# A change to a kernel

A Trainium2 kernel in raw Bass. Each change is traced through the code before it is run; then its result is given, and at the end why.

## The inputs

From the reference program:

~~~python
kernel_name = 'mk_prb_d1_jaxref_r8_eb7d6d'
~~~

The reference program's inputs, by name, type and shape:

~~~text
L0_attn_x: float32 [4, 1024, 128]
L0_attn_norm_g: float32 [128]
L0_attn_norm_b: float32 [128]
L0_attn_qw: float32 [128, 128]
L0_attn_kw: float32 [128, 128]
L0_attn_vw: float32 [128, 128]
L0_attn_ow: float32 [128, 128]
L0_attn_ob: float32 [128]
L0_attn_ffn_norm_g: float32 [128]
L0_attn_ffn_norm_b: float32 [128]
L0_attn_w1: float32 [256, 128]
L0_attn_b1: float32 [256]
L0_attn_w2: float32 [128, 256]
L0_attn_b2: float32 [128]
L0_ffn_wqkv: float32 [2, 128, 1536]
L0_ffn_q_scale: float32 [2, 64]
L0_ffn_k_scale: float32 [2, 64]
L0_ffn_wo: float32 [2, 512, 128]
L0_ffn_ln_g: float32 [2, 128]
L0_ffn_ln_b: float32 [2, 128]
L0_ffn_w1: float32 [2, 128, 682]
L0_ffn_b1: float32 [2, 682]
L0_ffn_w2: float32 [2, 341, 128]
L0_ffn_b2: float32 [2, 128]
~~~

## The kernel

This version passes the check below. Parts that the changes do not touch are left out, as marked.

~~~python
from contextlib import ExitStack
import concourse.bass as bass
import numpy as np
from concourse import mybir
F32 = mybir.dt.float32
BF16 = mybir.dt.bfloat16
ALU = mybir.AluOpType
ACT = mybir.ActivationFunctionType
AX = mybir.AxisListType
P = 128
NB = 4
T = 1024
NT = T // P
D = 128
RH, RD = 16, 8
BL = 32
NBL = P // BL
NG = 4
DEPTH = 2
H, DH = 8, 64
INNER = H * DH
WIN = 64
HID = int(D * 4 * 2 / 3)
CHUNKS = [(0, 128), (128, 128), (256, HID - 256)]
NC = len(CHUNKS)
EPS = 1e-5
MASKED = -1e30
C_ID, C_GRP, C_GQ, C_GK, C_BD, C_VM, C_CAUSAL = 0, 128, 256, 384, 512, 640, 768
# ... lines 29 to 31 left out
def constants():
# ... lines 33 to 48 left out
    half = np.arange(0, DH, 2, dtype=f)
# ... lines 50 to 58 left out
    cos, sin = np.cos(fr), np.sin(fr) * sign
# ... lines 60 to 62 left out
    before = (i[:WIN, None] <= i[None, :WIN])
# ... lines 64 to 71 left out
def need(eng, sem, value):
    if isinstance(value, int) and value <= 0:
        return
    eng.wait_ge(sem, value)
def program(nc, a, out):
    with ExitStack() as ctx:
        def sb(name, shape, dt=F32):
            return ctx.enter_context(nc.sbuf_tensor(name, shape, dt))
        def sem(name):
            return ctx.enter_context(nc.semaphore(name))
        cst = sb("cst", [P, C_END])
        ident = cst[:, C_ID:C_ID + P]
# ... lines 84 to 92 left out
        hidden = sb("hidden", [P, NC * NB * P])
# ... lines 94 to 101 left out
        w1 = sb("w1", [P, DEPTH, 2 * HID])
        w2 = sb("w2", [P, DEPTH, NC, D])
        b1c = sb("b1c", [P, DEPTH, 2, NC])
        b1e = sb("b1e", [P, DEPTH, 2, NC])
# ... lines 106 to 110 left out
        aT = sb("aT", [P, 8, P])
        x = sb("x", [P, NB, NT, D])
        x1T = x[:, :, :, :].rearrange("p b t d -> p b (t d)")
# ... lines 114 to 130 left out
        rn = sb("rn", [P, 2, 2 * H])
        m1 = sb("m1", [P, 2, 2 * INNER])
        m2 = sb("m2", [P, 2, 2 * INNER])
        qkn = sb("qkn", [P, 2, 2 * INNER])
        xn = m1[:, :, 0:NB * D].rearrange("p u (b d) -> p u b d", b=NB)
        qT = sb("qT", [P, 4, P])
# ... lines 137 to 152 left out
        hnT = sb("hnT", [P, NB * P])
        gg = sb("gg", [P, 2, NB * P])
        hf = hidden[:, :].rearrange("p (k n) -> p k n", k=NC)
# ... lines 156 to 162 left out
        aqkT = sb("aqkT", [P, 2, 2, P])
        araw = pr[:, :, :, :].rearrange("p u h n -> p (u h) n")[:, 0:8, :]
        state = sb("state", [P, NB, P])
        vx = m2[:, 0, :].rearrange("p (u c n) -> p u c n", u=2, c=NBL)
# ... lines 167 to 174 stand in the diff
        xs = sb("xs", [P, NB, D])
        osb = aqkT[:, :, :, :].rearrange("p u g n -> p (u g) n")
        pQK = ctx.enter_context(nc.psum_tensor("pQK", [P, 1024], F32))
        pV = ctx.enter_context(nc.psum_tensor("pV", [P, 512], F32))
# ... lines 179 to 184 stand in the diff
        memset_done, mask_done = sem("memset_done"), sem("mask_done")
        xst_done, agg_done, st_done, var_done, rstd_done, xn_done, xnt_mm, xnt_ev, cs_done = (
            sem(n) for n in ("xst_done", "agg_done", "st_done", "var_done", "rstd_done", "xn_done", "xnt_mm", "xnt_ev", "cs_done"))
        awt_mm, awt_ev, be_mm, be_done, w1g_done, rope_done = (
            sem(n) for n in ("awt_mm", "awt_ev", "be_mm", "be_done", "w1g_done", "rope_done"))
        gn = [{n: sem(f"gn{k}_{n}") for n in ("agg", "dve", "mm", "var", "rs", "done")} for k in range(2)]
        LS = {n: sem(n) for n in (
            "carried", "v_kept", "h_ready", "qk_mm", "v_mm", "sq_done", "ss_done", "mul_done", "max_ss", "rn_done", "add_done",
            "qkn_done", "t_mm", "t_ev", "v_ev", "s_mm", "mx_done", "sub_done", "exp_done",
# ... lines 194 to 196 left out
        A = {n: sem(f"a_{n}") for n in (
            "xa", "xa4", "qkv_mm", "sqq", "v", "floor", "rs", "qk", "t_mm", "t_ev", "vx_mm", "vx", "kx", "qx", "st_mm", "sm",
            "kv_mm", "kvm", "before", "y_mm", "yt", "state", "ow_mm", "x1", "cs")}
        G = {n: sem(f"g_{n}") for n in ("xa", "w1_mm", "silu", "w2_mm", "att", "fin", "fin_mm", "xs", "osb", "out")}
# ... lines 201 to 209 left out
        def step_count(step):
            return NT * step[0] + step[1]
        def count(step, b):
            return NB * step_count(step) + b
# ... lines 214 to 217 left out
        def at(new, old, k):
            step = new if k >= 0 else old
            return (step, k % NB, count(step, k % NB)) if step else None
# ... lines 221 to 233 left out
        def _(sp):
# ... lines 235 to 237 left out
            for l in range(DEPTH):
# ... lines 239 to 242 left out
                sp.dma_start(w2[0:CHUNKS[2][1], l, 2, :], a["L0_ffn_w2"][l, 2 * P:HID, :]).then_inc(w_ld, 16)
            sp.dma_start(xs[:, :, :], x_steps[0]).then_inc(G["xs"], 16)
            sp.wait_ge(G["osb"], 1)
            sp.dma_start(out_steps[0], osb[:, :, :]).then_inc(G["out"], 16)
            with sp.Fori(1, NT) as t:
                sp.wait_ge(G["out"], 16 * t)
                sp.dma_start(xs[:, :, :], x_steps[t]).then_inc(G["xs"], 16)
                sp.wait_ge(G["osb"], t + 1)
                sp.dma_start(out_steps[t], osb[:, :, :]).then_inc(G["out"], 16)
            sp.wait_ge(G["out"], 16 * NT)
        def pool_slot(eng, new, old, k):
            S = LS
            if old and k == 0 and not is_start(old):
                need_apart(eng, S["hs"], 2 * step_count(old))
                if is_first(old):
                    eng.memset(xr[:, :, 0:1], 0.0).then_inc(S["xr_carried"], 1)
                else:
# ... lines 260 to 271 stand in the diff
                eng.tensor_scalar(lvar[:, :], lmv[:, :, 1], EPS, None, ALU.add).then_inc(S["ln_eps"], 1)
# ... lines 273 to 287 stand in the diff
            eng.tensor_scalar(ars[:, b % 2, :], ass[:, b % 2, :], 1e-24, None, ALU.max).then_inc(A["floor"], 1)
            eng.wait_ge(A["floor"], n + 1)
            eng.tensor_tensor(ars[:, b % 2, :], ars[:, b % 2, :], half_neg[:, 0:2], ALU.pow).then_inc(A["rs"], 1)
        def pool_retention(eng, t):
            for b in range(NB):
# ... lines 293 to 298 stand in the diff
            eng.wait_ge(A["t_ev"], n + 1)
            need(eng, A["st_mm"], n - 1)
            eng.tensor_tensor(kx[:, b % 2, :, :, :],
                              aqkT[:, b % 2, 1, :].rearrange("p (c n) -> p c n", c=NBL).unsqueeze(2).broadcast_to(shape),
                              place_mask.unsqueeze(1).unsqueeze(3).broadcast_to(shape), ALU.mult).then_inc(A["kx"], 1)
            need(eng, A["y_mm"], n - 1)
            eng.tensor_tensor(qx[:, b % 2, :, :, :],
                              aqkT[:, b % 2, 0, :].rearrange("p (c n) -> p c n", c=NBL).unsqueeze(2).broadcast_to(shape),
                              group_mask.unsqueeze(1).unsqueeze(3).broadcast_to(shape), ALU.mult).then_inc(A["qx"], 1)
# ... lines 308 to 312 left out
        def _(eng):
            eng.memset(half_neg[:, :], -0.5).then_inc(memset_done, 1)
            eng.memset(state[:, :, :], 0.0).then_inc(memset_done, 1)
# ... lines 316 to 347 left out
        def act_shift(eng, step, b):
            src = xnT if step[0] == 0 else x2T
            need(eng, LS["qk_mm"], count(step, b) - 3)
            for rows, back in ((slice(0, 64), 0), (slice(64, P), 1)):
                eng.activation(hT[rows, b, :], src[rows, b, bass.ds(step[1] * P + 1 - back, P)],
                               ACT.Copy).then_inc(LS["h_ready"], 1)
        def act_slot(eng, new, old, ff, k):
            S = LS
            if new:
                n = count(new, k)
                if k == 0:
                    if new[0] == 1:
                        eng.wait_ge(S["x2_done"], new[1] + 1)
# ... lines 361 to 363 left out
                if not is_start(new):
                    need(eng, S["o_mm"], n - 3)
                    eng.activation(vmix[k][64:P, :, 0:DH], vown[k][64:P, :, 0:DH], ACT.Copy).then_inc(S["v_kept"], 1)
                    eng.activation(kT[k][:, :, P:P + WIN], kT[k][:, :, WIN:P], ACT.Copy).then_inc(S["carried"], 1)
# ... lines 368 to 378 stand in the diff
                    eng.wait_ge(S["v_kept"], n - 3)
# ... lines 380 to 409 stand in the diff
                eng.wait_ge(S["xr_done"], count(old, NB - 1) + 1)
# ... lines 411 to 416 stand in the diff
        def act_output(eng, step, b):
            if step:
                eng.wait_ge(LS["ot_mm"], count(step, b) + 1)
                eng.activation(oT[:, :, :], pM[:, :].rearrange("p (c n) -> p c n", c=4), ACT.Copy).then_inc(LS["ot_ev"], 1)
        def act_gelu(eng, step):
            S, l, ct = LS, step[0], step_count(step)
            for k, (lo, m) in enumerate(CHUNKS):
# ... lines 424 to 430 stand in the diff
            n = 4 * t + b
            if b == 0:
                eng.wait_ge(A["xa"], 4 * t + 4)
            need(eng, A["vx_mm"], n - 1)
            eng.activation(xa4[:, b % 2, :, :, :],
                           xa[:, b, :].rearrange("p (c n) -> p c n", c=NBL).unsqueeze(2).broadcast_to(
                               [P, NBL, NG, BL]), ACT.Copy).then_inc(A["xa4"], 1)
            eng.wait_ge(A["qkv_mm"], n + 1)
            need(eng, A["rs"], n - 1)
# ... lines 440 to 444 left out
            eng.activation(av[:, b % 2, :], pV[:, 2 * P:3 * P], ACT.Copy).then_inc(A["v"], 1)
        def act_retention(eng, t):
            for k in range(NB + 1):
                if k < NB:
                    n = 4 * t + k
                    eng.wait_ge(A["t_mm"], n + 1)
                    need(eng, A["qx"], n - 1)
                    eng.activation(aqkT[:, k % 2, :, :], pS[:, 0:256].rearrange("p (g n) -> p g n", g=2),
                                   ACT.Copy).then_inc(A["t_ev"], 1)
                if k + 1 < NB:
                    act_retention_project(eng, t, k + 1)
                if k > 0:
                    b = k - 1
                    eng.wait_ge(A["y_mm"], 4 * t + b + 1)
# ... lines 459 to 465 stand in the diff
                eng.wait_ge(G["w1_mm"], 2 * t + j + 1)
                eng.activation(afh[:, j, :], pQK[:, j * 512:(j + 1) * 512], ACT.Silu, bias=c("b1a", j)).then_inc(G["silu"], 1)
        @block.scalar
        def _(eng):
            eng.dma_start(cst[:, :], a["k_cst"]).then_inc(cst_ld, 16)
            eng.dma_start(mask32[:, :, :], a["k_mask"]).then_inc(cst_ld, 16)
            for k, n in enumerate(("qw", "kw", "vw", "ow")):
# ... lines 473 to 487 left out
            with nc.allow_non_contiguous_dma(reason="one value per partition"):
                for l in range(DEPTH):
                    for s in range(2):
                        row = a["L0_ffn_b1"][l, s * HID:(s + 1) * HID]
                        eng.dma_start(b1c[:, l, s, 0:2], row[0:256].rearrange("(c p) -> p c", p=P)).then_inc(col_ld, 16)
                        eng.dma_start(b1c[0:HID - 256, l, s, 2:3], row[256:HID].rearrange("(p o) -> p o", o=1)).then_inc(col_ld, 16)
            for g in range(2):
                eng.wait_ge(awt_mm, g + 1)
                eng.activation(aT[:, 4 * g:4 * g + 4, :], pT[:, 512 * g:512 * g + 512].rearrange("p (k n) -> p k n", k=4),
                               ACT.Copy).then_inc(awt_ev, 1)
            eng.wait_ge(memset_done, 3)
            with eng.Fori(0, NT) as t:
                eng.wait_ge(xnt_mm, t + 1)
                eng.activation(xnT[:, :, bass.ds(t * P + 1, P)], pM[:, :].rearrange("p (b n) -> p b n", b=NB),
                               ACT.Copy).then_inc(xnt_ev, 1)
# ... lines 503 to 505 left out
            def body(new, old, ff):
                for k in range(NB):
                    act_slot(eng, new, old, ff, k)
# ... lines 509 to 515 stand in the diff
            cos = rope[l][:, t, 0:2, :].unsqueeze(2).broadcast_to([P, 2, H, DH])
            sin = rope[l][:, t, 2:4, :].rearrange("p g (s d) -> p g s d", s=2).unsqueeze(2).broadcast_to([P, 2, H, 2, 32])
            eng.wait_ge(S["sq_done"], n + 1)
# ... lines 519 to 532 stand in the diff
            sc = pS[:, :].rearrange("p (h n) -> p h n", h=H)
            eng.tensor_reduce(mx[:, :], sc, AX.X, ALU.max).then_inc(S["mx_done"], 1)
            eng.wait_ge(S["mx_done"], n + 1)
            eng.tensor_tensor(pr[:, b % 2, :, :], sc, mx[:, :].unsqueeze(2).broadcast_to([P, H, P]),
                              ALU.subtract).then_inc(S["sub_done"], 1)
        def dve_output(eng, n):
            S = LS
            po = pS[:, :].rearrange("p (g z) -> p g z", g=2)[:, :, 0:4 * (DH + 1)].rearrange("p g (h d) -> p g h d", h=4)
            eng.wait_ge(S["o_mm"], n + 1)
            eng.reciprocal(rec[:, :, :], po[:, :, :, DH]).then_inc(S["rec_done"], 1)
            eng.wait_ge(S["rec_done"], n + 1)
            eng.tensor_tensor(o[:, :].rearrange("p (c g d) -> p g c d", g=2, d=DH), po[:, :, :, 0:DH],
                              rec[:, :, :].unsqueeze(3).broadcast_to([P, 2, 4, DH]), ALU.mult).then_inc(S["o_done"], 1)
        def dve_residual(eng, step, b):
            S, (l, t), n = LS, step, count(step, b)
            src = xnT if l == 0 else x2T
            eng.wait_ge(S["wo_mm"], n + 1)
            if not is_start(step):
                eng.wait_ge(S["xr_carried"], step_count(step))
            eng.tensor_tensor(xr[:, b, 1:1 + P], pM[:, 0:P], src[:, b, bass.ds(t * P + 1, P)],
                              ALU.add).then_inc(S["xr_done"], 1)
        def dve_slot(eng, new, old, ff, k):
# ... lines 555 to 578 stand in the diff
                dve_ln(eng, old)
        def dve_ln(eng, step):
            S, ct = LS, step_count(step)
            eng.wait_ge(S["ln_mm"], ct + 1)
            for b in range(NB):
                eng.bn_stats(lbst[:, b, :], pM[:, b * D:(b + 1) * D]).then_inc(S["ln_bst"], 1)
            need_apart(eng, S["ln_bst"], NB * ct + NB)
            for b in range(NB):
                eng.bn_aggr(lmv[:, b, :], lbst[:, b, :]).then_inc(S["ln_st"], 1)
        def dve_ln_apply(eng, step):
            S, ct = LS, step_count(step)
            eng.wait_ge(S["ln_rs"], ct + 1)
# ... lines 591 to 603 stand in the diff
                                     in1=xr[:, :, 1:1 + P], op0=ALU.add, op1=ALU.add).then_inc(S["x2_done"], 1)
        def dve_retention_in(eng, t):
            need(eng, A["qkv_mm"], 4 * t)
            for b in range(NB):
                eng.tensor_scalar(xa[:, b, :], xnT[:, b, bass.ds(t * P + 1, P)], gsc[0][:, b:b + 1], gsh[0][:, b:b + 1],
                                  ALU.mult, ALU.add).then_inc(A["xa"], 1)
        def dve_retention_qk(eng, t, b):
            n = 4 * t + b
            eng.wait_ge(A["rs"], n + 1)
            eng.wait_ge(A["v"], n + 1)
            need(eng, A["kv_mm"], n - 1)
            for g, dec in enumerate((decay_q, decay_k)):
                eng.scalar_tensor_tensor(out=aqk[:, b % 2, g, :], in0=pV[:, g * P:(g + 1) * P],
# ... lines 617 to 623 stand in the diff
                    eng.wait_ge(A["vx_mm"], n + 1)
                    need(eng, A["y_mm"], n - 1)
                    eng.tensor_tensor(vx[:, k % 2, :, :], pT[:, 0:512].rearrange("p (c n) -> p c n", c=NBL),
                                      value_mask.unsqueeze(1).broadcast_to([P, NBL, P]), ALU.mult).then_inc(A["vx"], 1)
                    eng.wait_ge(A["kv_mm"], n + 1)
                    need(eng, A["state"], n - 1)
                    eng.tensor_tensor(before[:, k % 2, :, :], pQK[:, 512:1024].rearrange("p (c n) -> p c n", c=NBL),
                                      same_head.unsqueeze(1).broadcast_to([P, NBL, P]), ALU.mult).then_inc(A["kvm"], 1)
                    eng.wait_ge(A["kvm"], n + 1)
                    eng.tensor_tensor(before[:, k % 2, :, :], before[:, k % 2, :, :],
                                      state[:, k, :].unsqueeze(1).broadcast_to([P, NBL, P]), ALU.add).then_inc(A["before"], 1)
                if k + 1 < NB:
                    dve_retention_qk(eng, t, k + 1)
                if k > 0:
# ... lines 638 to 640 left out
                    eng.tensor_scalar(state[:, b, :], before[:, b % 2, NBL - 1, :], state_decay, None,
                                      ALU.mult).then_inc(A["state"], 1)
                if k < NB:
                    n = 4 * t + k
                    eng.wait_ge(A["st_mm"], n + 1)
                    eng.tensor_tensor(sm[:, k % 2, :, :, :],
# ... lines 647 to 654 stand in the diff
            for b in range(NB):
                eng.bn_stats(cbst[1][:, b, t, :], x1T[:, b, bass.ds(t * P, P)]).then_inc(A["cs"], 1)
        def dve_block_in(eng, t):
            for b in range(NB):
                eng.tensor_scalar(xa[:, b, :], x1T[:, b, bass.ds(t * P, P)], gsc[1][:, b:b + 1], gsh[1][:, b:b + 1],
                                  ALU.mult, ALU.add).then_inc(G["xa"], 1)
        def dve_block_out(eng, t):
            eng.wait_ge(G["w2_mm"], t + 1)
            eng.scalar_tensor_tensor(out=att[:, :, :], in0=pM[:, :].rearrange("p (b n) -> p b n", b=NB), scalar=c("b2a"),
                                     in1=x1T[:, :, bass.ds(t * P, P)], op0=ALU.add, op1=ALU.add).then_inc(G["att"], 1)
            eng.wait_ge(LS["x2_done"], NT + t + 1)
            eng.wait_ge(G["att"], t + 1)
            eng.tensor_tensor(fin[:, :, :], fin[:, :, :], att[:, :, :], ALU.add).then_inc(G["fin"], 1)
        def dve_final(eng, t):
            eng.wait_ge(G["fin_mm"], t + 1)
            eng.wait_ge(G["xs"], 16 * t + 16)
            eng.tensor_tensor(osb[:, :, :], pM[:, :].rearrange("p (b d) -> p b d", b=NB), xs[:, :, :],
                              ALU.add).then_inc(G["osb"], 1)
# ... lines 673 to 696 left out
        def _(eng):
# ... lines 698 to 731 left out
            last = HID - 256
            eng.tensor_tensor(b1e[:, :, :, 0:2], pb[:, :, :, 0:2], b1c[:, :, :, 0:2], ALU.add).then_inc(be_done, 1)
            eng.tensor_tensor(b1e[0:last, :, :, 2], pb[0:last, :, :, 2], b1c[0:last, :, :, 2], ALU.add).then_inc(be_done, 1)
            dve_group_norm(eng, 0, c("ng"), c("nb"))
            eng.wait_ge(rope_done, 6 * DEPTH)
            def body(new, old, ff):
                for k in range(NB):
                    dve_slot(eng, new, old, ff, k)
                if new and new[0] == 0:
                    dve_retention(eng, new[1])
            def between():
                eng.wait_ge(A["cs"], NB * NT)
                dve_group_norm(eng, 1, c("fg"), c("fb"))
            run_bodies(eng, body, between)
        def pe_turn(eng, b, n):
            S = LS
# ... lines 748 to 756 stand in the diff
            need(eng, S["sub_done"], n)
            need(eng, S["o_done"], n - 1)
            if b == 2:
                eng.wait_ge(A["x1"], step[1] + 1 if step[0] == 0 else NT)
            mask = mask16[:, 0 if is_first(step) else 1, :].unsqueeze(1).broadcast_to([P, 4, P])
            for g in range(2):
                eng.matmul(pS[:, g * 512:(g + 1) * 512], mask16[:, 2, :], mask, start=True, stop=False,
# ... lines 764 to 778 left out
        def pe_turn_weights(eng, b, n, turned):
            S = LS
            eng.wait_ge(S["exp_done"], n + 1)
            need(eng, S["pt_ev"], n)
            if turned:
                eng.wait_ge(S["t_ev"], 2 * (n + 2))
            for j in range(8):
                mm = eng.transpose(pT[:, j * P:(j + 1) * P], pr[:, b % 2, j, :], ident)
            mm.then_inc(S["pt_mm"], 1)
# ... lines 788 to 802 left out
        def pe_turn_output(eng, n):
            S = LS
            eng.wait_ge(S["o_done"], n + 1)
            need(eng, S["xr_done"], n)
            for j in range(4):
                mm = eng.transpose(pM[:, j * P:(j + 1) * P], o[:, j * P:(j + 1) * P], ident)
            mm.then_inc(S["ot_mm"], 1)
        def pe_wo(eng, l, n):
            eng.wait_ge(LS["ot_ev"], n + 1)
            for j in range(4):
                mm = eng.matmul(pM[:, 0:P], wo[:, l, j, :], oT[:, j, :], start=(j == 0), stop=(j == 3))
            mm.then_inc(LS["wo_mm"], 1)
        def pe_slot(eng, new, old, ff, k):
            S = LS
# ... lines 817 to 835 stand in the diff
                for j in range(2):
                    eng.matmul(pQK[:, j * 512:(j + 1) * 512], aT[:, 4 + j, :], xa[:, :, :], start=True,
# ... lines 838 to 853 stand in the diff
                    eng.wait_ge(G["silu"], 2 * ff[1] + 2)
                for g in range(2):
# ... lines 856 to 861 stand in the diff
                pe_turn_output(eng, count(old, 0))
            if k > 0 and old:
                pe_wo(eng, old[0], count(old, k))
            if k == NB - 1 and new and new[0] == 0:
                pe_retention_project(eng, new[1], 0)
            if weighted:
                pe_values(eng, weighted[1], weighted[2], turned)
            if k == 0 and old:
# ... lines 870 to 875 stand in the diff
                    mm = eng.matmul(pM[:, :], aT[:, 6 + j, :], afh[:, j, :], start=(j == 0), stop=(j == 1))
                mm.then_inc(G["w2_mm"], 1)
            if k == 2 and block_ffn:
                eng.wait_ge(G["fin"], ff[1] + 1)
                if old:
                    eng.wait_ge(S["xr_done"], count(old, 2) + 1)
                for b in range(NB):
                    mm = eng.transpose(pM[:, b * P:(b + 1) * P], fin[:, b, :], ident)
                mm.then_inc(G["fin_mm"], 1)
            if k == NB - 1 and old:
                eng.wait_ge(S["hs"], 2 * step_count(old) + 2)
# ... lines 887 to 906 stand in the diff
                mm = eng.matmul(pM[:, :], w2[0:m, l, k, :], hf[0:m, k, :], start=(k == 0), stop=(k == NC - 1))
            mm.then_inc(S["w2_mm"], 1)
        def pe_retention_project(eng, t, b):
            n = 4 * t + b
            if b == 0:
                eng.wait_ge(A["xa"], 4 * t + 4)
                eng.wait_ge(LS["v_ev"], 2 * (4 * t + 4))
            need(eng, A["qk"], 2 * n)
            eng.matmul(pV[:, 0:3 * P], xa[:, b, :], aT[:, 0:3, :], start=True, stop=True).then_inc(A["qkv_mm"], 1)
        def pe_retention(eng, t):
            eng.wait_ge(LS["pt_ev"], 4 * t + 1)
            eng.wait_ge(LS["o_done"], 4 * t + 1)
            for k in range(NB + 1):
                if k < NB:
                    n = 4 * t + k
                    eng.wait_ge(A["qk"], 2 * n + 2)
# ... lines 923 to 928 left out
                if k < NB:
# ... lines 930 to 935 left out
                    if k == 0:
                        eng.wait_ge(LS["mul_done"], 8 * t + 8)
                    need(eng, A["kvm"], n)
                    for c_ in range(NBL):
                        rows = slice(0, (c_ + 1) * BL)
                        mm = eng.matmul(pQK[:, 512 + c_ * P:512 + (c_ + 1) * P], aqk[rows, k % 2, 1, :], av[rows, k % 2, :],
                                        start=True, stop=True)
                    mm.then_inc(A["kv_mm"], 1)
                if k > 0:
                    b = k - 1
# ... lines 946 to 956 stand in the diff
                    n = 4 * t + k
                    eng.wait_ge(A["kx"], n + 1)
                    eng.wait_ge(A["qx"], n + 1)
                    need(eng, A["sm"], n)
                    for c_ in range(NBL):
# ... lines 962 to 969 stand in the diff
        @block.tensor
        def _(eng):
            eng.wait_ge(cst_ld, 32)
            eng.wait_ge(aw_ld, 16 * 6)
            for g in range(2):
                for j in range(4):
                    mm = eng.transpose(pT[:, g * 512 + j * P:g * 512 + (j + 1) * P], araw[:, 4 * g + j, :], ident)
# ... lines 977 to 990 left out
            for l in range(DEPTH):
                for s in range(2):
                    for k, (lo, m) in enumerate(CHUNKS):
                        at = 64 + (l * 2 + s) * NC + k
# ... lines 995 to 1032 left out
~~~

## The check

Each version is built for the chip and then run in the instruction-level simulator with its race detector on. The run must end, and the outputs must be finite and agree with the reference within bounds. A version can fail by a data race, a semaphore race, a deadlock, NaN or inf, wrong values, a read of memory that it has not written, or a refusal by the build. The simulator fills memory that was never written with NaN and refuses most reads of bytes that still belong to an earlier tile. The race detector takes semaphore waits and drains, with what follows from them, as order. Queue order serves between TensorE's matmuls and transposes, except in the row-tile case below; on another engine it does not order a compute instruction's write after an earlier compute instruction's read, whatever the distance. It also counts as data races, when nothing orders them, two engines on one PSUM bank and 32-partition quadrant, reads included; two matmuls from different row tiles of one tiling mode into one bank and quadrant; and two Pool instructions in which different Q7 cores both read or both write the same 16 partitions, the cores being counted from each operand's start partition. A wait on an engine's compute instruction covers its earlier compute instructions. Most reads of SBUF or PSUM bytes last written under another tensor's name are refused, padding included.

## Change 1, to the kernel above

~~~diff
--- before.py
+++ after.py
@@ -167,8 +167,8 @@
         kx = sq[:, :].rearrange("p (u c j n) -> p u c j n", u=2, c=NBL, j=NG)
         qx = prT[:, :, :].rearrange("p h n -> p (h n)").rearrange("p (u c g n) -> p u c g n", u=2, c=NBL, g=NG)
         sm = m1[:, 0, :].rearrange("p (u c g n) -> p u c g n", u=2, c=NBL, g=NG)
-        before = m1[:, 1, :].rearrange("p (u c n) -> p u c n", u=2, c=NBL)
-        ayT = m2[:, 1, 0:NB * P]
+        before = hidden[:, 0:2 * NBL * P].rearrange("p (u c n) -> p u c n", u=2, c=NBL)
+        ayT = gg[:, 0, :]
         afh = xa4[:, :, :, :, :].rearrange("p s c g n -> p s (c g n)")
         att = state
         fin = aqk[:, :, :, :].rearrange("p u g n -> p (u g) n")
@@ -179,6 +179,8 @@
         pT = ctx.enter_context(nc.psum_tensor("pT", [P, 1024], F32))
         pS = ctx.enter_context(nc.psum_tensor("pS", [P, 1024], F32))
         pM = ctx.enter_context(nc.psum_tensor("pM", [P, 512], F32))
+        ffn_banks = (pT, pS, pT)
+        y_banks = (pT, pS)
         x_ld = [sem(f"x_ld{b}") for b in range(NB)]
         cst_ld, tab_ld, aw_ld, w_ld, gain_ld, col_ld = (
             sem(n) for n in ("cst_ld", "tab_ld", "aw_ld", "w_ld", "gain_ld", "col_ld"))
@@ -260,12 +262,12 @@
                     eng.tensor_copy(xr[:, :, 0:1], xr[:, :, P:P + 1]).then_inc(S["xr_carried"], 1)
             if new:
                 n = count(new, k)
+                if k == NB - 1 and new[0] == 0:
+                    pool_retention_norm(eng, new[1], 0)
                 need_apart(eng, S["ss_done"], n + 1)
                 eng.tensor_scalar(rn[:, k % 2, :], ss[:, k % 2, :], 1e-24, None, ALU.max).then_inc(S["max_ss"], 1)
                 eng.wait_ge(S["max_ss"], n + 1)
                 eng.tensor_tensor(rn[:, k % 2, :], rn[:, k % 2, :], half_neg[:, 0:2 * H], ALU.pow).then_inc(S["rn_done"], 1)
-            if k == NB - 1 and new and new[0] == 0:
-                pool_retention_norm(eng, new[1], 0)
             if old and k == NB - 1:
                 ct = step_count(old)
                 need_apart(eng, S["ln_st"], NB * ct + NB)
@@ -273,15 +275,22 @@
                 eng.wait_ge(S["ln_eps"], ct + 1)
                 eng.tensor_tensor(lrs[:, :], lvar[:, :], half_neg[:, 0:NB], ALU.pow).then_inc(S["ln_rs"], 1)
             if new:
-                eng.wait_ge(S["mul_done"], 2 * n + 2)
-                eng.tensor_tensor(m1[:, k % 2, :], m1[:, k % 2, :], m2[:, k % 2, :], ALU.add).then_inc(S["add_done"], 1)
-                eng.wait_ge(S["add_done"], n + 1)
-                eng.wait_ge(S["rn_done"], n + 1)
-                need(eng, S["t_mm"], n - 1)
-                eng.tensor_tensor(qkn[:, k % 2, :].rearrange("p (h d) -> p h d", d=DH),
-                                  m1[:, k % 2, :].rearrange("p (h d) -> p h d", d=DH),
-                                  rn[:, k % 2, :].unsqueeze(2).broadcast_to([P, 2 * H, DH]),
-                                  ALU.mult).then_inc(S["qkn_done"], 1)
+                if not (k == NB - 1 and new[0] == 0):
+                    pool_add(eng, n, k)
+                    pool_scale(eng, n, k)
+        def pool_add(eng, n, k):
+            S = LS
+            eng.wait_ge(S["mul_done"], 2 * n + 2)
+            eng.tensor_tensor(m1[:, k % 2, :], m1[:, k % 2, :], m2[:, k % 2, :], ALU.add).then_inc(S["add_done"], 1)
+        def pool_scale(eng, n, k):
+            S = LS
+            eng.wait_ge(S["add_done"], n + 1)
+            eng.wait_ge(S["rn_done"], n + 1)
+            need(eng, S["t_mm"], 2 * (n - 1))
+            eng.tensor_tensor(qkn[:, k % 2, :].rearrange("p (h d) -> p h d", d=DH),
+                              m1[:, k % 2, :].rearrange("p (h d) -> p h d", d=DH),
+                              rn[:, k % 2, :].unsqueeze(2).broadcast_to([P, 2 * H, DH]),
+                              ALU.mult).then_inc(S["qkn_done"], 1)
         def pool_retention_norm(eng, t, b):
             n = 4 * t + b
             need_apart(eng, A["sqq"], 2 * n + 2)
@@ -293,6 +302,10 @@
                 pool_mask_qk(eng, t, b)
                 if b < NB - 1:
                     pool_retention_norm(eng, t, b + 1)
+                if b == 0:
+                    pool_add(eng, count((0, t), NB - 1), NB - 1)
+                if b == 1:
+                    pool_scale(eng, count((0, t), NB - 1), NB - 1)
         def pool_mask_qk(eng, t, b):
             n = 4 * t + b
             shape = [P, NBL, NG, BL]
@@ -368,11 +381,12 @@
             turned = at(new, old, k - 2)
             if turned:
                 step, b, m = turned
-                eng.wait_ge(S["t_mm"], m + 1)
-                eng.activation(qT[:, :, :], pT[:, 0:512].rearrange("p (c n) -> p c n", c=4), ACT.Copy).then_inc(S["t_ev"], 1)
+                eng.wait_ge(S["t_mm"], 2 * m + 1)
                 if not is_start(step):
                     eng.wait_ge(S["carried"], m - 3)
                 eng.activation(kT[b][:, :, 0:P], pT[:, 512:1024].rearrange("p (c n) -> p c n", c=4), ACT.Copy).then_inc(S["t_ev"], 1)
+                eng.wait_ge(S["t_mm"], 2 * m + 2)
+                eng.activation(qT[:, :, :], pT[:, 0:512].rearrange("p (c n) -> p c n", c=4), ACT.Copy).then_inc(S["t_ev"], 1)
             if new:
                 eng.wait_ge(S["v_mm"], n + 1)
                 if not is_start(new):
@@ -380,30 +394,27 @@
                 values = pV[:, :].rearrange("p (h d) -> p h d", h=H)
                 eng.activation(vown[k][:, :, 0:DH], values, ACT.Copy).then_inc(S["v_ev"], 1)
                 eng.activation(vmix[k][0:64, :, 0:DH], values[0:64], ACT.Copy).then_inc(S["v_ev"], 1)
-            if k > 0:
-                act_output(eng, old, k)
             if ff and ff[0] == 1 and k == 1:
                 act_block_ffn(eng, ff[1])
-            if ff and k == 0:
-                eng.wait_ge(S["hnt_mm"], step_count(ff) + 1)
-                eng.activation(hnT[:, :], pM[:, :], ACT.Copy).then_inc(S["hnt_ev"], 1)
             weighted = at(new, old, k - 3)
             if weighted:
                 eng.wait_ge(S["pt_mm"], weighted[2] + 1)
                 eng.activation(prT[:, :, :], pT[:, :].rearrange("p (h n) -> p h n", h=H), ACT.Copy).then_inc(S["pt_ev"], 1)
-            if k == 0:
-                if turned:
-                    act_exp(eng, b, m)
-                if ff:
-                    act_gelu(eng, ff)
+            if k > 0:
+                act_output(eng, old, k)
+            if ff and k == 0:
+                eng.wait_ge(S["hnt_mm"], step_count(ff) + 1)
+                eng.activation(hnT[:, :], pM[:, :], ACT.Copy).then_inc(S["hnt_ev"], 1)
+            if k == 0 and turned:
+                act_exp(eng, b, m)
             if new:
                 eng.wait_ge(S["qk_mm"], n + 1)
                 need(eng, S["ss_done"], n)
                 eng.activation(sq[:, :], pQK[:, :], ACT.Square).then_inc(S["sq_done"], 1)
             if k == 0:
+                if ff:
+                    act_gelu(eng, ff)
                 act_output(eng, old, 0)
-            elif turned:
-                act_exp(eng, b, m)
             if k == NB - 1 and new and new[0] == 0:
                 act_retention_project(eng, new[1], 0)
             if old and k == NB - 1:
@@ -411,6 +422,8 @@
                 need(eng, S["hnt_mm"], step_count(old))
                 eng.activation(hs[0:64, :, :], xr[0:64, :, 1:1 + P], ACT.Copy).then_inc(S["hs"], 1)
                 eng.activation(hs[64:P, :, :], xr[64:P, :, 0:P], ACT.Copy).then_inc(S["hs"], 1)
+            if k > 0 and turned:
+                act_exp(eng, b, m)
         def act_exp(eng, b, n):
             eng.wait_ge(LS["sub_done"], n + 1)
             eng.activation(pr[:, b % 2, :, :], pr[:, b % 2, :, :], ACT.Exp).then_inc(LS["exp_done"], 1)
@@ -424,7 +437,7 @@
                 eng.wait_ge(S["ag_mm"], NC * ct + k + 1)
                 if k >= 2:
                     eng.wait_ge(S["hf_done"], NC * ct + k - 1)
-                pag = pQK if k % 2 == 0 else pT
+                pag = ffn_banks[k]
                 eng.activation(gg[0:m, k % 2, :], pag[0:m, 512:1024], ACT.Gelu,
                                bias=b1e[0:m, l, 1, k:k + 1]).then_inc(S["gelu_done"], 1)
         def act_retention_project(eng, t, b):
@@ -459,7 +472,7 @@
                     for g in range(NG):
                         r = slice(BL * g, BL * g + BL)
                         eng.activation(ayT[r, b * P:(b + 1) * P].rearrange("p (c n) -> p c n", c=NBL),
-                                       pT[r, 512:1024].rearrange("p (c g n) -> p c g n", c=NBL, g=NG)[:, :, g, :],
+                                       y_banks[b % 2][r, 512:1024].rearrange("p (c g n) -> p c g n", c=NBL, g=NG)[:, :, g, :],
                                        ACT.Copy).then_inc(A["yt"], 1)
         def act_block_ffn(eng, t):
             for j in range(2):
@@ -509,7 +522,7 @@
                 if new and new[0] == 0:
                     act_retention(eng, new[1])
             run_bodies(eng, body, lambda: None)
-        def dve_rotate(eng, step, k, weighted):
+        def dve_rotate(eng, step, k, weighted, ff=None):
             S, (l, t), n = LS, step, count(step, k)
             qk = pQK[:, :].rearrange("p (g h d) -> p g h d", g=2, h=H)
             rot = pQK[:, :].rearrange("p (g h s d) -> p g h s d", g=2, h=H, s=2)[:, :, :, ::-1, :]
@@ -519,14 +532,16 @@
             need(eng, S["max_ss"], n - 1)
             eng.tensor_reduce(ss[:, k % 2, :], sq[:, :].rearrange("p (h d) -> p h d", d=DH), AX.X,
                               ALU.add).then_inc(S["ss_done"], 1)
+            if weighted:
+                dve_output(eng, weighted[2])
             need(eng, S["add_done"], n - 1)
             need(eng, S["qkn_done"], n - 1)
-            eng.tensor_tensor(m1[:, k % 2, :].rearrange("p (g h d) -> p g h d", g=2, h=H), qk, cos,
-                              ALU.mult).then_inc(S["mul_done"], 1)
-            if weighted:
-                dve_output(eng, weighted[2])
-            eng.tensor_tensor(m2[:, k % 2, :].rearrange("p (g h s d) -> p g h s d", g=2, h=H, s=2), rot, sin,
-                              ALU.mult).then_inc(S["mul_done"], 1)
+            for i, (m, src, by, sizes) in enumerate(((m1, qk, cos, {"d": DH}), (m2, rot, sin, {"s": 2, "d": 32}))):
+                shape = "p (g h d) -> p g h d" if i == 0 else "p (g h s d) -> p g h s d"
+                eng.tensor_tensor(m[:, k % 2, :].rearrange(shape, g=2, h=H, **sizes), src, by,
+                                  ALU.mult).then_inc(S["mul_done"], 1)
+                if i == 0 and ff:
+                    dve_hidden(eng, ff, 0)
         def dve_scores(eng, b, n):
             S = LS
             eng.wait_ge(S["s_mm"], n + 1)
@@ -555,24 +570,38 @@
             retain = k == NB - 1 and new and new[0] == 0
             if retain:
                 dve_retention_in(eng, new[1])
-            turned = at(new, old, k - 2)
             if ff and k == 0:
                 dve_ln_apply(eng, ff)
+            if old and k == 0 and old[0] == 0:
+                dve_retention_out(eng, old[1])
+            turned = at(new, old, k - 2)
             if turned:
                 dve_scores(eng, turned[1], turned[2])
-            if ff and k == 0:
-                dve_ffn(eng, ff)
             if k > 0 and old:
                 dve_residual(eng, old, k)
             weighted = at(new, old, k - 3)
-            if new:
+            if k == 0 and ff:
+                if ff[0] == 1:
+                    dve_block_in(eng, ff[1])
+                if new:
+                    dve_rotate(eng, new, 0, None, ff)
+                else:
+                    dve_hidden(eng, ff, 0)
+                dve_hidden(eng, ff, 1)
+                dve_hidden(eng, ff, 2)
+                dve_ffn_out(eng, ff)
+                if weighted:
+                    dve_output(eng, weighted[2])
+            elif new:
                 dve_rotate(eng, new, k, weighted)
             elif weighted:
                 dve_output(eng, weighted[2])
             if k == 0 and old:
                 dve_residual(eng, old, 0)
-            if ff and ff[0] == 1:
-                (dve_block_in, dve_block_out, dve_final, lambda *_: None)[k](eng, ff[1])
+            if ff and ff[0] == 1 and k == 1:
+                dve_block_out(eng, ff[1])
+            if ff and ff[0] == 1 and k == 2:
+                dve_final(eng, ff[1])
             if retain:
                 dve_retention_qk(eng, new[1], 0)
             if old and k == NB - 1:
@@ -591,13 +620,14 @@
             for b in range(NB):
                 eng.tensor_scalar(hn[:, b, :], pM[:, b * D:(b + 1) * D], lmv[:, b, 0:1], lrs[:, b:b + 1],
                                   ALU.subtract, ALU.mult).then_inc(S["hn_done"], 1)
-        def dve_ffn(eng, step):
+        def dve_hidden(eng, step, k):
+            S, l, ct = LS, step[0], step_count(step)
+            m, pag = CHUNKS[k][1], ffn_banks[k]
+            eng.wait_ge(S["gelu_done"], NC * ct + k + 1)
+            eng.scalar_tensor_tensor(out=hf[0:m, k, :], in0=pag[0:m, 0:512], scalar=b1e[0:m, l, 0, k:k + 1],
+                                     in1=gg[0:m, k % 2, :], op0=ALU.add, op1=ALU.mult).then_inc(S["hf_done"], 1)
+        def dve_ffn_out(eng, step):
             S, (l, t), ct = LS, step, step_count(step)
-            for k, (lo, m) in enumerate(CHUNKS):
-                pag = pQK if k % 2 == 0 else pT
-                eng.wait_ge(S["gelu_done"], NC * ct + k + 1)
-                eng.scalar_tensor_tensor(out=hf[0:m, k, :], in0=pag[0:m, 0:512], scalar=b1e[0:m, l, 0, k:k + 1],
-                                         in1=gg[0:m, k % 2, :], op0=ALU.add, op1=ALU.mult).then_inc(S["hf_done"], 1)
             eng.wait_ge(S["w2_mm"], ct + 1)
             dst = x2T[:, :, bass.ds(t * P + 1, P)] if l == 0 else fin[:, :, :]
             eng.scalar_tensor_tensor(out=dst, in0=pM[:, :].rearrange("p (b n) -> p b n", b=NB), scalar=c("b2", l),
@@ -617,7 +647,7 @@
                                          scalar=ars[:, b % 2, g:g + 1], in1=dec, op0=ALU.mult,
                                          op1=ALU.mult).then_inc(A["qk"], 1)
         def dve_retention(eng, t):
-            eng.wait_ge(LS["qkn_done"], 4 * t + 4)
+            eng.wait_ge(LS["qkn_done"], 4 * t + 3)
             for k in range(NB + 1):
                 if k < NB:
                     n = 4 * t + k
@@ -647,8 +677,9 @@
                                       pQK[:, 0:512].rearrange("p (c g n) -> p c g n", c=NBL, g=NG),
                                       causal.unsqueeze(1).unsqueeze(1).broadcast_to([P, NBL, NG, BL]),
                                       ALU.mult).then_inc(A["sm"], 1)
+        def dve_retention_out(eng, t):
             eng.wait_ge(A["ow_mm"], t + 1)
-            eng.scalar_tensor_tensor(out=x1T[:, :, bass.ds(t * P, P)], in0=pS[:, 512:1024].rearrange("p (b n) -> p b n", b=NB),
+            eng.scalar_tensor_tensor(out=x1T[:, :, bass.ds(t * P, P)], in0=pS[:, 0:512].rearrange("p (b n) -> p b n", b=NB),
                                      scalar=c("ob"), in1=xnT[:, :, bass.ds(t * P + 1, P)], op0=ALU.add,
                                      op1=ALU.add).then_inc(A["x1"], 1)
             eng.wait_ge(A["x1"], t + 1)
@@ -748,9 +779,10 @@
             eng.wait_ge(S["qkn_done"], n + 1)
             need(eng, S["t_ev"], 2 * n)
             need(eng, S["pt_ev"], n - 1)
-            for j in range(8):
-                mm = eng.transpose(pT[:, j * P:(j + 1) * P], qkn[:, b % 2, j * P:(j + 1) * P], ident)
-            mm.then_inc(S["t_mm"], 1)
+            for half in (1, 0):
+                for j in range(4 * half, 4 * half + 4):
+                    mm = eng.transpose(pT[:, j * P:(j + 1) * P], qkn[:, b % 2, j * P:(j + 1) * P], ident)
+                mm.then_inc(S["t_mm"], 1)
         def pe_scores(eng, step, b, n):
             S = LS
             eng.wait_ge(S["t_ev"], 2 * n + 2)
@@ -817,19 +849,17 @@
             block_ffn = ff and ff[0] == 1
             turned = at(new, old, k - 2)
             weighted = at(new, old, k - 3)
+            if k == 0 and old and old[0] == 0:
+                eng.wait_ge(A["yt"], NG * (4 * old[1] + 3))
             if turned:
                 pe_turn(eng, turned[1], turned[2])
+            if k == 0 and old and old[0] == 0:
+                pe_retention_out(eng, old[1])
             if new:
                 l, n = new[0], count(new, k)
                 eng.wait_ge(S["h_ready"], 2 * n + 2)
                 need(eng, S["v_ev"], 2 * n)
                 eng.matmul(pV[:, :], hT[:, k, :], wqkv[:, l, 1024:1536], start=True, stop=True).then_inc(S["v_mm"], 1)
-            if k > 0 and old:
-                if k == 2 and block_ffn:
-                    eng.wait_ge(G["att"], ff[1] + 1)
-                if k == 3 and block_ffn:
-                    eng.wait_ge(G["osb"], ff[1] + 1)
-                pe_turn_output(eng, count(old, k))
             if k == 1 and block_ffn:
                 need(eng, S["mul_done"], 2 * n if new else 0)
                 eng.wait_ge(G["xa"], 4 * ff[1] + 4)
@@ -838,16 +868,20 @@
                                stop=True).then_inc(G["w1_mm"], 1)
             if turned:
                 pe_scores(eng, *turned)
+            if weighted:
+                pe_turn_weights(eng, weighted[1], weighted[2], turned)
             if k == 0 and ff:
                 ct = step_count(ff)
                 eng.wait_ge(S["hn_done"], NB * ct + NB)
                 for b in range(NB):
                     mm = eng.transpose(pM[:, b * P:(b + 1) * P], hn[:, b, :], ident)
                 mm.then_inc(S["hnt_mm"], 1)
-            if weighted:
-                pe_turn_weights(eng, weighted[1], weighted[2], turned)
-            if k == 0 and ff:
-                pe_ffn(eng, ff, weighted)
+            if k > 0 and old:
+                if k == 2 and block_ffn:
+                    eng.wait_ge(G["att"], ff[1] + 1)
+                if k == 3 and block_ffn:
+                    eng.wait_ge(G["osb"], ff[1] + 1)
+                pe_turn_output(eng, count(old, k))
             if new:
                 need(eng, S["mul_done"], 2 * n)
                 if k == 1 and block_ffn:
@@ -856,6 +890,8 @@
                     mm = eng.matmul(pQK[:, g * 512:(g + 1) * 512], hT[:, k, :], wqkv[:, l, g * 512:(g + 1) * 512],
                                     start=True, stop=True)
                 mm.then_inc(S["qk_mm"], 1)
+            if k == 0 and ff:
+                pe_ffn(eng, ff, turned, weighted)
             if k == 0 and old:
                 if ff:
                     eng.wait_ge(S["x2_done"], step_count(ff) + 1)
@@ -870,6 +906,7 @@
                 pe_wo(eng, old[0], count(old, 0))
             if k == 1 and block_ffn:
                 eng.wait_ge(G["silu"], 2 * ff[1] + 2)
+                eng.wait_ge(S["x2_done"], NT + ff[1] + 1)
                 if old:
                     eng.wait_ge(S["xr_done"], count(old, 1) + 1)
                 for j in range(2):
@@ -887,20 +924,19 @@
                 for b in range(NB):
                     mm = eng.transpose(pM[:, b * P:(b + 1) * P], hs[:, b, :], ident)
                 mm.then_inc(S["ln_mm"], 1)
-        def pe_ffn(eng, step, weighted):
+        def pe_ffn(eng, step, turned, weighted):
             S, l, ct = LS, step[0], step_count(step)
             eng.wait_ge(S["hnt_ev"], ct + 1)
-            last = isinstance(step[1], int) and ct == DEPTH * NT - 1
-            eng.wait_ge(S["mul_done"], 2 * NB * (ct + (1 if last else 2)))
             if weighted:
                 eng.wait_ge(S["pt_ev"], weighted[2] + 1)
             for k, (lo, m) in enumerate(CHUNKS):
-                pag = pQK if k % 2 == 0 else pT
+                if k == 1 and turned:
+                    eng.wait_ge(S["sub_done"], turned[2] + 1)
                 if k == 2:
                     eng.wait_ge(S["hf_done"], NC * ct + 1)
                 for s in range(2):
-                    mm = eng.matmul(pag[0:m, s * 512:(s + 1) * 512], w1[:, l, s * HID + lo:s * HID + lo + m], hnT[:, :],
-                                    start=True, stop=True)
+                    mm = eng.matmul(ffn_banks[k][0:m, s * 512:(s + 1) * 512], w1[:, l, s * HID + lo:s * HID + lo + m],
+                                    hnT[:, :], start=True, stop=True)
                 mm.then_inc(S["ag_mm"], 1)
             for k, (lo, m) in enumerate(CHUNKS):
                 eng.wait_ge(S["hf_done"], NC * ct + k + 1)
@@ -946,11 +982,11 @@
                     n = 4 * t + b
                     eng.wait_ge(A["sm"], n + 1)
                     eng.wait_ge(A["before"], n + 1)
-                    need(eng, A["yt"], NG * n)
+                    need(eng, A["yt"], NG * (n - 1))
                     for c_ in range(NBL):
                         cols = slice(512 + c_ * P, 512 + (c_ + 1) * P)
-                        eng.matmul(pT[:, cols], vx[:, b % 2, c_, :], sm[:, b % 2, c_, :, :], start=True, stop=False)
-                        mm = eng.matmul(pT[:, cols], before[:, b % 2, c_ - 1, :] if c_ else state[:, b, :],
+                        eng.matmul(y_banks[b % 2][:, cols], vx[:, b % 2, c_, :], sm[:, b % 2, c_, :, :], start=True, stop=False)
+                        mm = eng.matmul(y_banks[b % 2][:, cols], before[:, b % 2, c_ - 1, :] if c_ else state[:, b, :],
                                         qx[:, b % 2, c_, :, :], start=False, stop=True)
                     mm.then_inc(A["y_mm"], 1)
                 if k < NB:
@@ -962,8 +998,9 @@
                         mm = eng.matmul(pQK[:, c_ * P:(c_ + 1) * P], kx[:, k % 2, c_, :, :], qx[:, k % 2, c_, :, :],
                                         start=True, stop=True)
                     mm.then_inc(A["st_mm"], 1)
+        def pe_retention_out(eng, t):
             eng.wait_ge(A["yt"], NG * (4 * t + 4))
-            eng.matmul(pS[:, 512:1024], aT[:, 3, :], ayT[:, :], start=True, stop=True).then_inc(A["ow_mm"], 1)
+            eng.matmul(pS[:, 0:512], aT[:, 3, :], ayT[:, :], start=True, stop=True).then_inc(A["ow_mm"], 1)
         def pe_group_norm(eng, k):
             eng.wait_ge(gn[k]["dve"], 3)
             eng.matmul(pV[:, 0:2 * NB], group_avg, cst2[:, :, :], start=True, stop=True).then_inc(gn[k]["mm"], 1)
~~~

### Trace

**Step 1. Hunks in order.**
- `before` becomes `hidden[:, 0:1024]` and `ayT` becomes `gg[:, 0, :]`.
- `ffn_banks = (pT, pS, pT)` and `y_banks = (pT, pS)` are new.
- Pool: retention norm goes ahead of the slot-3 rn. `pool_add` and `pool_scale` of slot 3 go into `pool_retention`. The `t_mm` threshold doubles.
- ACT: the kT copy comes before qT, act_output after prT, exp at slot end, Square before gelu. Gelu and yT use the new banks.
- DVE: `dve_output` precedes the muls (at k=0 with `ff` it comes after them, and FFN chunk 0 sits between them), and retention_out moves to the next body's slot 0 and reads `pS[:, 0:512]`. The qkn wait becomes 4t+3.
- PE: split turn with two `t_mm` increments, moved retention_out, later turn_output and pe_ffn, no mul_done wait in pe_ffn, an added x2_done wait, and the yt wait relaxed to NG*(n-1).

**Step 2. Does `before` in `hidden` collide with hf?** It covers hf chunks 0 and 1. PE reads hf in the w2 matmuls, and `dve_ffn_out` waits `w2_mm` at slot 0 before retention writes `before`. The other way, PE y matmuls and DVE's state update read `before`, then the next slot 0 writes hf. That hf write waits `gelu_done`, from `ag_mm`, and PE issued it after `hn_done` of a DVE instruction later than the state update. Both reads are ordered. The storage name stays `hidden`.

**Step 3. Does `ayT` in `gg[:, 0]` survive until its matmul?** ACT writes it in retention t, and PE reads it in slot 0 of the next body. Gelu chunk 0 overwrites it after `ag_mm`, later on PE than `ow_mm`. In reverse, DVE's last gg[:,0] read is hf chunk 2. ACT's yT write waits `y_mm`, and PE waited `before` from DVE, later than that read. Ordered.

**Step 4. Split turn counts.** PE increments once after j=4..7 (bank 1, k) and once after j=0..3 (bank 0, q). For m=0 ACT waits 1, then 2. For m=9 it waits 19, then 20. ACT may read bank 1 while PE writes bank 0, which are different banks. The earlier scores' reads of qT and kT precede on PE. Pool's qkn reuse waits `2 * (n - 1)`: for n=7 that is 12, the completed turn of index 5, the last user of that half.

**Step 5. Deferred slot 3 of Pool.** With t=0, n=3: Pool adds m1[:,1] and m2[:,1] during retention. sm and vx occupy m1[:,0] and m2[:,0], whose last pool reader is index 2, so `qkn_done >= 4t+3` fits. DVE next writes half 1 at n=5 with `add_done >= 4` and `qkn_done >= 4`, so index 3 is finished. pool_scale wants `t_mm >= 4`, met by PE slot 3 turning b=1.

**Step 6. Is rn rewritten under Pool's own earlier read?** Pool order alone would not cover this. For n=4, rn[:,0] was read by the scale of index 2. Pool waits `ss_done >= 5`, which follows Square, `qk_mm`, and PE's slot-0 turn that waited `qkn_done >= 3`. For n=5 the turn of index 3 does the same.

**Step 7. y banks.** b=0,2 use pT bank 1, and b=1,3 use pS bank 1. For b=2, n=4t+2, the wait is yt >= 4(4t+1), so b=0 is evacuated. For b=3 it is 4(4t+2), so b=1 is evacuated. At entry pS was last read for scores b=1 and output b=0, and `o_done >= 4t+1` covers both because DVE issued the scores read first. Transposed q/k sit in pS bank 0, a separate bank.

**Step 8. Start of the next body.** PE waits yt 4(4t+3), so b=2 has left pT before pe_turn, while b=3 is in pS. Retention_out waits 4(4t+4) and writes pS bank 0, whose aqkT reader was an earlier ACT instruction. pe_scores then wants A x1 for b=2. DVE issues retention_out before dve_scores, and PE issues the output matmul before scores. No cycle.

**Step 9. FFN banks.** Chunk 0 in pT waits `pt_ev` of weighted, and the turned copies were awaited in pe_turn_weights. Chunk 1 in pS waits `sub_done` of turned. Chunk 2 in pT waits hf chunk 0, which itself waited gelu. pe_values rewrites pS after the w2 loop waited all three hf increments. With turned absent (the last ff), the last o read precedes `o_done` awaited by turn_output.

**Step 10. Can slot 0 lock up?** PE: turn, output, v, scores, weights, hnT, qk, FFN. ACT: k/q copies, v, prT, hnT, exp, Square, three gelus, output. DVE: LN apply, x1, scores, ss, mul, hf0, mul, hf1, hf2, x2, output. Square needs qk, mul needs Square, and gelu 2 needs hf0. All are earlier on each queue. DVE's first mul at n=4 needs add_done 3, not the deferred add.

**Step 11. Slot 3.** Pool's norm(0) waits `sqq`, from ACT project(0), from `qkv_mm`; none needs Pool's slot-3 rn. DVE's output(b=0) waits `o_mm`, which PE issues after projection. ACT's exp(b=1) now trails hs, and DVE's residual that hs needs precedes the rotate. This progresses.

**Step 12. Removed mul_done wait.** FFN no longer touches pQK. Block w1 with `new` empty has `need(..., 0)`, but G xa comes from DVE block_in after the last rotate, so pQK reads are covered. The silu wait guards the later qk. The added `x2_done` wait protects pM before block w2 and refers to slot 0 of the same body.

**Step 13. The o tile.** Output of index m must follow the transpose of m-1. In slots 0 to 3, PE issues turn_output before pe_values, so `o_mm` carries that order.

**Step 14. Does `between` see every cs?** It waits `A["cs"] >= NB * NT`, and t=7 cs now comes from slot 0 of the body with old=(0,7). If run_bodies called it before that body, DVE would stall. The run_bodies lines are left out, so the position is not guessed. Its result is first needed at ff=(1,0), after that body.

**Step 15. Operands.** m1 rearranges as 2·8·64 and m2 as 2·8·2·32, both 1024. Matmuls stay at 512 fp32, one bank. Pool touches only SBUF, as the Trainium skill's GPSIMD page requires.

**Step 16. Weighing.** No printed line yields a fault. The riskiest new access is the y matmul for odd b into pS bank 1, closed by the `o_done >= 4t+1` wait and the yt count. The unseen place of `between` is the remaining exposure. The forecast is a pass.

Verdict before the run: it passes the check (chance of passing: 75 in 100).

### Result

The version passed the check.

## Why change 1 passed

A near version failed with a data race:

~~~text
PsumBankConflict: PSUM bank conflict (core 0): Activation READ(pT) and the earlier PE WRITE(pT) both use PSUM bank 4, partitions 0-31, and nothing orders them: the earlier instruction is PE instruction #253 and engine Activation is only synchronized with PE instructions through #249.
Prior Instruction I-3608 :  PE Matmult out=[dt.float32@pT_set+896:[[1024, 128], [1, 128]]] in=[dt.float32@cst_set:[[809, 128], [1, 128]], dt.float32@qkn_set+896:[[2048, 128], [1, 128]]] start_tensor_calc=True stop_tensor_calc=True is_transpose=True tile_size=(128, 128) tile_position=(0, 0)  update:S[t_mm]++1
[cut]
~~~

From that version to this one (the hunks that bear on the fault; 2 others are left out):

~~~diff
--- before.py
+++ after.py
@@ -181,4 +181,5 @@
         pM = ctx.enter_context(nc.psum_tensor("pM", [P, 512], F32))
         ffn_banks = (pT, pS, pT)
+        y_banks = (pT, pS)
         x_ld = [sem(f"x_ld{b}") for b in range(NB)]
         cst_ld, tab_ld, aw_ld, w_ld, gain_ld, col_ld = (
@@ -472,5 +473,5 @@
                         r = slice(BL * g, BL * g + BL)
                         eng.activation(ayT[r, b * P:(b + 1) * P].rearrange("p (c n) -> p c n", c=NBL),
-                                       pT[r, 512:1024].rearrange("p (c g n) -> p c g n", c=NBL, g=NG)[:, :, g, :],
+                                       y_banks[b % 2][r, 512:1024].rearrange("p (c g n) -> p c g n", c=NBL, g=NG)[:, :, g, :],
                                        ACT.Copy).then_inc(A["yt"], 1)
         def act_block_ffn(eng, t):
@@ -849,4 +850,6 @@
             turned = at(new, old, k - 2)
             weighted = at(new, old, k - 3)
+            if k == 0 and old and old[0] == 0:
+                eng.wait_ge(A["yt"], NG * (4 * old[1] + 3))
             if turned:
                 pe_turn(eng, turned[1], turned[2])
@@ -980,9 +983,9 @@
                     eng.wait_ge(A["sm"], n + 1)
                     eng.wait_ge(A["before"], n + 1)
-                    need(eng, A["yt"], NG * n)
+                    need(eng, A["yt"], NG * (n - 1))
                     for c_ in range(NBL):
                         cols = slice(512 + c_ * P, 512 + (c_ + 1) * P)
-                        eng.matmul(pT[:, cols], vx[:, b % 2, c_, :], sm[:, b % 2, c_, :, :], start=True, stop=False)
-                        mm = eng.matmul(pT[:, cols], before[:, b % 2, c_ - 1, :] if c_ else state[:, b, :],
+                        eng.matmul(y_banks[b % 2][:, cols], vx[:, b % 2, c_, :], sm[:, b % 2, c_, :, :], start=True, stop=False)
+                        mm = eng.matmul(y_banks[b % 2][:, cols], before[:, b % 2, c_ - 1, :] if c_ else state[:, b, :],
                                         qx[:, b % 2, c_, :, :], start=False, stop=True)
                     mm.then_inc(A["y_mm"], 1)
~~~

The weak point is the seam after retention. PE's `pe_turn` in slot 0 of the next body writes pT columns 512:1024 first, for b=2, while ACT may still be copying the last y tiles. The turn's own waits (`qkn_done`, `t_ev`, `pt_ev`) say nothing of `yt`.

Two things protect it: `y_banks[b % 2]` puts b=3 in pS, and `eng.wait_ge(A["yt"], NG * (4 * old[1] + 3))` before the turn proves b=2 copied out of pT. Within retention, `NG * (n - 1)` proves b-2 evacuated.

The near version kept every y in pT, and its last `yt` wait before the turn, `NG * n` at b=3 in `pe_retention`, proved only the copies through b=2; the full count stood later, in `pe_retention_out`. The message fits: a transpose to pT+896 from qkn+896 (j=7, half 0), with `t_mm`, is the end of the first half-turn of an even b. ACT was synchronized only through #249, and #253 is that transpose. The ACT reader is not printed; likely it is the `ayT` copy of b=3, g=0, which reads partitions 0-31.

The rule, from the check's text and the PSUM skill page, is that two engines on one bank and quadrant need an order. On a chip this could collide, or overwrite y before it is copied (not run).

The trace in hindsight. The forecast was right. Step 8 decided it: yt reaches 4(4t+3) before the turn and b=3 sits in pS. Step 7 closed the reuse inside retention.

Step 1 is false in "exp at slot end": that holds only for k > 0; at k=0 `act_exp` comes before Square, as step 10 has it. The verdict does not rest on it.

The other counts recompute: 19 and 20 for m=9, 12 for n=7, 4 for the deferred scale, add_done 3 at n=4. Step 14 rested on left-out `run_bodies` lines. The pass settles for the simulator that the moved `cs` increments do not stall `between`. Step 16 put the greatest risk at the odd-b y matmul; the near run shows the seam of step 8 was the place that broke.

To carry over. When a PSUM evacuation is left to overlap the next loop body, check that body's first writer of the same bank: it needs either a wait that covers the evacuating copies, directly or through other engines' waits, or a different bank or quadrant for the tiles not yet covered.
